# A change to a kernel

A Trainium2 kernel in raw Bass. Each change is traced through the code before it is run; then its result is given, and at the end why.

## The inputs

From the reference program:

~~~python
kernel_name = 'mk_recurrent_d2_jaxref_r8_7bb7ac'
~~~

The reference program's inputs, by name, type and shape:

~~~text
L0_attn_x: float32 [2, 1024, 128]
L0_attn_Wqkv: float32 [128, 384]
L0_attn_bqkv: float32 [384]
L0_attn_Wproj: float32 [128, 128]
L0_attn_bproj: float32 [128]
L0_ffn_norm_gamma: float32 [128]
L0_ffn_slot_norm_gamma: float32 [128]
L0_ffn_slot_embeds: float32 [8, 64, 128]
L0_ffn_w1: float32 [8, 128, 512]
L0_ffn_b1: float32 [8, 512]
L0_ffn_w2: float32 [8, 512, 128]
L0_ffn_b2: float32 [8, 128]
L1_attn_w_qkv: float32 [384, 128]
L1_attn_b_qkv: float32 [384]
L1_attn_w_out: float32 [128, 128]
L1_attn_b_out: float32 [128]
L1_ffn_wg: float32 [128, 16]
L1_ffn_bg: float32 [16]
L1_ffn_w1: float32 [16, 128, 32]
L1_ffn_b1: float32 [16, 32]
L1_ffn_w2: float32 [16, 32, 128]
L1_ffn_b2: float32 [16, 128]
L1_ffn_gamma: float32 [128]
L1_ffn_beta: float32 [128]
~~~

## The kernel

This version passes the check below. Parts that the changes do not touch are left out, as marked.

~~~python
from contextlib import ExitStack
import concourse.bass as bass
import numpy as np
from concourse import mybir
F32 = mybir.dt.float32
BF16 = mybir.dt.bfloat16
I32 = mybir.dt.int32
ALU = mybir.AluOpType
ACT = mybir.ActivationFunctionType
AX = mybir.AxisListType
P = 128
B, T, E = 2, 1024, 128
NT = B * T // P
TB = T // P
H, D = 16, 8
HG = 4
# ... lines 17 to 30 left out
BANK = 512
LN_EPS = 1e-5
NE0, SL0, HID0 = 8, 64, 512
NB0 = NE0 * SL0 // P
HC0 = HID0 // P
NE1, F1 = 16, 32
FC1 = NE1 * F1 // P
CAP = T // 2
QC = 4
QW = T // QC
ROUNDS = 15
ROUTES = 4
BURST_END = (("hid", NE0 - 1), ("hid1", 1, FC1 - 1), ("hid1", 2, FC1 - 1), ("hid1", 3, FC1 - 1))
UNITS, STEP = [], []
for half in range(2):
    first = 4 * half
# ... lines 47 to 56 left out
NU = len(UNITS)
RING = NU // 3
# ... lines 59 to 65 left out
def place(step, head, j):
    first, count = STEP[step][0], STEP[step][1]
    for u in range(first, first + count):
        for piece in UNITS[u]:
            if piece[0] == j and piece[1] == head:
                return u, piece
# ... lines 72 to 95 stand in the diff
    "xr": (0, "", (("POOL", 3.7),)), "vg": (0, "", (("POOL", 0.46),)), "add": (0, "", (("POOL", 2.6),)),
    "store": (0, "", (("SP", 4.0),)), "ldmax": (0, "", (("SP", 1.3),)), "ldexp": (0, "", (("SP", 4.0),)),
# ... lines 98 to 100 left out
def cost(what):
    kind, arg = what[0], what[1:]
# ... lines 103 to 105 left out
    if kind == "exp":
        return COLUMN * BANK, "A", (("ACT", 0.54),)
    if kind == "pv":
        return COLUMN4 * sum(place(arg[1], 0, j)[1][3] for j in STEP[arg[1]][3]), "", ()
# ... lines 110 to 116 stand in the diff
    L, c = (arg + (0, 0))[:2]
# ... lines 118 to 134 stand in the diff
        return [({"left": "high", "middle": "left", "low": "middle"}[kind],) + arg]
# ... lines 136 to 144 stand in the diff
        return [("emb",)]
    if kind == "lt":
        return [("xrT", 2 * (L // NB0) + 1), ("xrT", 2 * (L // NB0)), ("embT",)] + ([("disp", L - 2, 1)] if L >= 2 else [])
# ... lines 148 to 158 stand in the diff
        return [("hid", 2 * L + 1)]
# ... lines 160 to 182 stand in the diff
        return [("routes", ROUTES - 1)]
    if kind == "count":
# ... lines 185 to 187 left out
    if kind == "limit":
        return [("total", ROUNDS - 1)]
# ... lines 190 to 202 stand in the diff
    if kind == "ldexp":
        return [("ldmax", n)] + ([("exp", n - 2, NU - 1)] if n >= 2 else [])
# ... lines 205 to 212 left out
    if kind == "exp":
        unit = n * NU + u - RING
        return ([("shift", n), ("ldexp", n)] if u == 0 else []) + (
            [("pv",) + divmod(summed_steps(unit) - 1, NS)] if unit >= 0 else [])
# ... lines 217 to 239 left out
def streams():
# ... lines 241 to 266 stand in the diff
    made.append([("shift", n) for n in groups])
    made.append([("exp", n, u) for n in groups for u in range(NU)])
# ... lines 269 to 277 left out
def schedule():
    rows = streams()
    price, tail, users, follows = {}, {}, {}, {}
    for row in rows:
        for k, what in enumerate(row):
# ... lines 283 to 287 left out
        pe, ring, takers = price[what]
        return pe + sum(us + HOP for _, us in takers) + (LAND if takers and takers[0][0] == "SP" or what[0] == "shift" else 0.0)
    def behind(what):
        pe, ring, takers = price[what]
# ... lines 292 to 294 left out
        return max(ends, default=0.0)
    stack = list(price)
    while stack:
        what = stack[-1]
# ... lines 299 to 305 left out
    clock = dict.fromkeys(ENGINES, 0.0)
    size = {"A": 3, "D": 2}
    rings = {"A": [0.0] * 3, "D": [0.0] * 2}
# ... lines 309 to 315 stand in the diff
            what = row[-1]
            kind = what[0]
            if burst and kind != burst and (kind == "exp" or kind in GELU or kind in ("silu", "es", "lt", "lg")):
# ... lines 319 to 333 stand in the diff
        kind = what[0]
# ... lines 335 to 341 stand in the diff
            clock[engine] = end = max(clock[engine], end + HOP if pe else end) + us
# ... lines 343 to 347 left out
        if kind in GELU:
# ... lines 349 to 351 left out
CELL, UNIT, NTH = {}, {}, {}
for what in ORDER:
    if cost(what)[1] == "A":
        CELL[what] = len(CELL)
    elif cost(what)[1] == "D":
        UNIT[what] = len(UNIT)
    NTH[what] = 1 + sum(w[0] == what[0] for w in NTH)
def summed(n, step):
    return n * NS + step + 1
def refine(eng, own, src, guess, work):
    for _ in range(3):
        own.link(eng.tensor_tensor(work, guess, guess, ALU.mult))
        own.link(eng.tensor_tensor(work, work, src, ALU.mult))
        own.link(eng.tensor_scalar(work, work, -0.5, 1.5, ALU.mult, ALU.add))
        own.link(eng.tensor_tensor(guess, guess, work, ALU.mult))
def normalise(eng, src, dst, mv, scale, tiles):
    for t in tiles:
        last = eng.tensor_scalar(dst[:, t, :], src[:, t, :], mv[:, t, 0:1], scale[:, t:t + 1], ALU.subtract, ALU.mult)
    return last
# ... lines 371 to 373 left out
    def link(self, ins):
        self.n += 1
        ins.then_inc(self.sem, 1)
        self.eng.wait_ge(self.sem, self.n)
# ... lines 378 to 380 left out
def block_kernel(nc, a, out):
    ctx = ExitStack()
    with ctx:
        def sb(name, shape, dt=F32):
            return ctx.enter_context(nc.sbuf_tensor(name, shape, dt))
        def sem(name):
            return ctx.enter_context(nc.semaphore(name))
# ... lines 388 to 390 left out
        xn = sb("xn", [P, NT, E])
        xnT = sb("xnT", [P, NT * P])
        rot = sb("rot", [P, 2, T])
        gate = sb("gate", [P, NT, E])
        ident = sb("ident", [P, P])
        identb = sb("identb", [P, P], BF16)
        maskq = sb("maskq", [P, P], BF16)
        stat = sb("stat", [P, 7, 16])
        root = sb("root", [P, 2, 3, NT])
        eroot = sb("eroot", [P, 3, NB0])
        mv = sb("mv", [P, NT, 2])
# ... lines 402 to 404 left out
        wqk = sb("wqk", [P, 2, E])
        wv = sb("wv", [P, E])
        wp = sb("wp", [P, E])
        bqk = sb("bqk", [P, 2])
        bv = sb("bv", [P, 2])
        bpb = sb("bpb", [P, E])
        rope = sb("rope", [P, 2, 2, BANK])
# ... lines 412 to 421 left out
        attT = sb("attT", [P, 2, BANK])
# ... lines 423 to 425 left out
        top = sb("top", [P, 2, HG, TB])
        shift = sb("shift", [P, 2, HG, TB], BF16)
# ... lines 428 to 435 left out
        F = sb("F", [P, 9984])
        xr = F[:, 0:2048].rearrange("p (t e) -> p t e", t=NT)
        dispT = F[:, 2048:4096].rearrange("p (r t) -> p r t", r=2)
        disp = F[:, 4096:6144].rearrange("p (r i c) -> p r i c", r=2, i=TB)
        slotsT = F[:, 6144:7168].rearrange("p (b c) -> p b c", b=B)
# ... lines 441 to 443 left out
        eo = F[:, 8704:9728].rearrange("p (b k d) -> p b k d", b=B, k=NB0)
# ... lines 445 to 448 left out
        combT = F[:, 2048:4096].rearrange("p (r k c) -> p r k c", r=4, k=NB0)
        rw1 = F[:, 0:512]
        rw2 = F[:, 512:1024].rearrange("p (f d) -> p f d", f=FC1)
        spread = F[:, 1024:3072].bitcast(BF16).rearrange("p (q b f c) -> p q b f c", q=QC, b=B, f=FC1)
        rb2 = F[:, 3072:4096].rearrange("p (q b d) -> p q b d", q=QC, b=B)
        gam1 = F[:, 4096:4224]
        bet1 = F[:, 4224:4352]
        blocksum = F[:, 4352:4480]
        before = F[:, 4480:4608]
        bgb = F[:, 4608:4624]
        wg = F[:, 4624:4640]
# ... lines 460 to 463 left out
        rows = F[:, 4920:5176]
        taken = F[:, 5176:5432]
        takenb = F[:, 5432:5560].bitcast(BF16)
        hit, greater, equal, prefix, nought = (F[:, 5560 + 256 * n:5816 + 256 * n] for n in range(5))
        sc = [w.rearrange("p (t e) -> p t e", t=NT) for w in (taken, hit, greater, equal, prefix, nought)]
        rhid = F[:, 5560:9656].rearrange("p (s t) -> p s t", s=2 * FC1)
        ps = ctx.enter_context(nc.psum_tensor("ps", [P, 8, BANK], F32))
        def bank(n):
            return ps[:, n, :]
        def quarter(n, k):
            return ps[:, n, P * k:P * k + P]
# ... lines 475 to 477 left out
        s_ident, s_masks, s_rot = sem("identity_in"), sem("masks_in"), sem("rotation_in")
# ... lines 479 to 483 left out
        s_units_full = sem("units_full")
        s_units_read = [sem(f"units_read{s}") for s in range(2)]
        s_cells_full, s_cells_read = sem("cells_full"), sem("cells_read")
        s_stat, s_norm, s_xr = sem("row_moments"), sem("normed"), sem("soft_xr")
        s_embstat, s_emb = sem("slot_moments"), sem("soft_emb")
        s_summed, s_high, s_left, s_middle, s_low = (sem(w) for w in ("summed", "high", "less_high", "middle", "low"))
# ... lines 490 to 495 left out
        s_colmax, s_colsum, s_diag, s_rowmax, s_rsum = sem("column_max"), sem("column_sum"), sem("column_scaled"), sem("row_max"), sem("row_scale")
        s_silu = sem("gate_ready")
        s_logit, s_es, s_route, s_count = sem("logits"), sem("logit_exps"), sem("route"), sem("count")
        s_limit, s_taken, s_lnstat, s_ln = sem("limit"), sem("taken"), sem("z_moments"), sem("z_scaled")
# ... lines 500 to 503 left out
        def _(sp):
# ... lines 505 to 514 left out
            for what in ORDER:
# ... lines 516 to 549 left out
                elif kind == "shift":
                    n, = arg
                    sp.wait_ge(s_cells_read, CELL[what] + 1)
                    for part in range(2):
                        sp.dma_start(qop[KR + part:KR + part + 1, n % 2, :, :],
                                     shiftT[HG * TB * part:HG * TB * part + HG * TB, :]).then_inc(s_shift_in[n % 2], 16)
# ... lines 556 to 568 stand in the diff
                elif kind == "ldwB":
                    last = UNIT["proj", 0, 3]
                    sp.wait_ge(s_units_read[last % 2], last // 2 + 1)
# ... lines 572 to 578 stand in the diff
                        sp.dma_start(dst, a[name]).then_inc(s_f1, 16)
                elif kind == "res":
                    c, = arg
                    b, half = divmod(c, 2)
# ... lines 583 to 587 left out
        def _(pool):
# ... lines 589 to 593 left out
            for what in ORDER:
# ... lines 595 to 601 stand in the diff
                    L, c, n = arg
                    pool.wait_ge(s_summed, NTH["sum", L, c, n])
                    pool.wait_ge(s_high, NTH["high", L, c, n])
                    pool.tensor_tensor(rope[:, 0, n, :], rope[:, 0, n, :], third[:, c % 2, n, 0, :],
                                       ALU.subtract).then_inc(s_left, 1)
                elif kind == "low":
                    L, c, n = arg
                    pool.wait_ge(s_left, NTH["left", L, c, n])
# ... lines 610 to 621 stand in the diff
                    for k in range(NB0):
                        last = pool.tensor_scalar(semb[:, k, :], semb[:, k, :], eroot[:, 1, k:k + 1], None, ALU.mult)
                    own.link(last)
                    pool.tensor_tensor(semb, semb, gam0[:, 1:2, :].to_broadcast([P, NB0, E]), ALU.mult).then_inc(s_emb, 1)
                elif kind == "xr":
# ... lines 627 to 633 stand in the diff
                    pool.tensor_tensor(xr[:, four, :], xr[:, four, :], gam0[:, 0:1, :].to_broadcast([P, 4, E]),
                                       ALU.mult).then_inc(s_xr, 1)
# ... lines 636 to 642 left out
                elif kind == "mask":
                    n, step = arg
                    first, number = STEP[step][0], STEP[step][1]
                    slot = first % RING
# ... lines 647 to 667 left out
                elif kind == "add":
                    L, c = arg
                    four = slice(4 * c, 4 * c + 4)
                    unit = UNIT["proj", L, c]
# ... lines 672 to 675 left out
                elif kind == "diag":
                    u, = arg
                    pool.wait_ge(s_colsum, NTH["diag", u])
# ... lines 679 to 691 stand in the diff
                                    (identb, "identb", s_masks), (maskq, "maskq", s_masks),
                                    (wp, "wp0", s_wB), (bpb, "bpb0", s_wB), (bv, "bv", s_bv)):
                act.dma_start(dst[:], a[name]).then_inc(done, 16)
            for what in ORDER:
                kind, arg = what[0], what[1:]
                at = 4 + CELL.get(what, 0) % 3
# ... lines 698 to 728 left out
                elif kind == "disp":
                    u, half = arg
                    act.wait_ge(s_cells_full, CELL[what] + 1)
                    act.activation(disp[:, u % 2, 4 * half:4 * half + 4, :].rearrange("p i c -> p (i c)"), bank(at), ACT.Copy
# ... lines 733 to 740 stand in the diff
                    act.wait_ge(s_cells_full, CELL[what] + 1)
                    if e >= 4:
                        act.wait_ge(s_units_full, UNIT["eo", (e - 4) // 2] + 1)
# ... lines 744 to 746 left out
                elif kind == "lg":
# ... lines 748 to 753 left out
                    last.then_inc(s_units_read[pair // 2], 1)
                elif kind == "ct":
                    t, = arg
# ... lines 757 to 775 stand in the diff
                    c = arg[1]
                    act.wait_ge(s_cells_full, CELL[what] + 1)
                    act.wait_ge(s_bv, 16)
                    act.activation(attT[:, c % 2, :], bank(at), ACT.Identity, bias=bv[:, arg[0]:arg[0] + 1]).then_inc(s_cells_read, 1)
                elif kind == "es":
                    act.wait_ge(s_logit, 1)
                    act.activation(sc[1], sc[0], ACT.Exp).then_inc(s_es, 1)
                elif kind == "hid1":
# ... lines 784 to 790 stand in the diff
                    n, u = arg
                    act.wait_ge(s_cells_full, CELL[what] + 1)
# ... lines 793 to 814 left out
        def _(dve):
# ... lines 816 to 860 left out
            for what in ORDER:
# ... lines 862 to 864 left out
                if kind == "stat":
                    L, c = arg
                    kinds, four = slice(0, 1 if L else 2), slice(4 * c, 4 * c + 4)
# ... lines 868 to 873 left out
                    if L == 0:
                        own.link(dve.reciprocal(root[:, 1, 0, four], root[:, 0, 0, four]))
# ... lines 876 to 901 stand in the diff
                        dve.memset(kop[64:KM, r], 1.0).then_inc(s_ones, 1)
# ... lines 903 to 943 left out
                elif kind == "heads":
                    L, b = arg
                    n = NG * L + GB * b + GB - 1
# ... lines 947 to 961 stand in the diff
                    routes(arg[0])
                elif kind == "rT":
                    dve.wait_ge(s_units_full, unit + 1)
# ... lines 965 to 994 left out
                elif kind == "offs":
                    dve.wait_ge(s_units_full, unit + 1)
                    dve.tensor_scalar(need[:, :], bank(pair)[:, 0:1], -1.0, float(CAP), ALU.mult, ALU.add
                                      ).then_inc(s_units_read[pair // 2], 1)
                    dve.wait_ge(s_units_read[pair // 2], unit // 2 + 1)
                    own.link(dve.scalar_tensor_tensor(equal, prefix, need[:, :], equal, ALU.is_le, ALU.mult))
# ... lines 1001 to 1016 stand in the diff
                elif kind == "max":
# ... lines 1018 to 1022 left out
                    dst = maxes[:, heads:heads + 2]
                    if pattern < 4:
                        src, dst = both, dst[:, :, 4 + pattern, 0]
                    elif pattern < 6:
                        i = 2 + 4 * (pattern - 4)
                        src, dst = both.rearrange("p h (n c) -> p h n c", n=2), dst[:, :, i:i + 2, 1]
# ... lines 1029 to 1041 left out
        def _(pe):
            def mm(out_, lhsT, rhs, first=True, last=True):
                return pe.matmul(out_, lhsT, rhs, start=first, stop=last)
            for what in ORDER:
                kind, arg = what[0], what[1:]
                cell, unit = CELL.get(what, 0), UNIT.get(what, 0)
                at, pair = 4 + cell % 3, 2 * (unit % 2)
                if what in CELL:
                    wait(pe, s_cells_read, cell - 2)
                if what in UNIT:
                    wait(pe, s_units_read[unit % 2], unit // 2)
# ... lines 1053 to 1059 stand in the diff
                elif kind == "v":
                    L, c = arg
                    pe.wait_ge(s_cells_read, CELL["xT", L, c] + 1)
                    pe.wait_ge(s_wA, 48 * (L + 1))
                    for k in range(4):
                        t = 4 * c + k
# ... lines 1066 to 1077 stand in the diff
                    for k in range(4):
                        last = pe.transpose(quarter(at, k), xr[:, 4 * c + k, :], ident[:, :])
                    last.then_inc(s_cells_full, 1)
                elif kind == "embT":
                    pe.wait_ge(s_emb, 1)
                    for k in range(NB0):
                        last = pe.transpose(quarter(at, k), semb[:, k, :], ident[:, :])
                    last.then_inc(s_cells_full, 1)
                elif kind == "lt":
# ... lines 1087 to 1091 left out
                elif kind == "disp":
                    u, half = arg
                    pe.wait_ge(s_diag, NTH["diag", u])
                    for k in range(4):
                        i = 4 * half + k
# ... lines 1097 to 1110 stand in the diff
                    last.then_inc(s_cells_full, 1)
                elif kind == "eo":
                    k, = arg
                    pe.wait_ge(s_cells_read, CELL["hid", 2 * k + 1] + 1)
                    for b in range(B):
                        for c in range(HC0):
                            for e in (2 * k, 2 * k + 1):
                                low = SL0 * (e % 2)
# ... lines 1119 to 1129 left out
                elif kind == "ct":
                    t, = arg
                    exped = UNIT["lg", t // 2]
                    pe.wait_ge(s_units_read[exped % 2], exped // 2 + 1)
                    for k in range(NB0):
# ... lines 1135 to 1149 stand in the diff
                    pe.wait_ge(s_heads, NTH["heads", L, c // 2])
# ... lines 1151 to 1154 left out
                elif kind == "proj":
                    L, c = arg
                    pe.wait_ge(s_wB, 32 * (L + 1))
                    pe.wait_ge(s_cells_read, CELL["attT", L, c] + 1)
                    for k in range(4):
# ... lines 1160 to 1169 stand in the diff
                    flat = two_banks(pair).rearrange("p n c -> p (n c)")
                    for i in range(TB):
# ... lines 1172 to 1181 left out
                elif kind == "hid1":
# ... lines 1183 to 1185 left out
                    mm(bank(at), rw1[:, P * f:P * f + P], xnT[:, BANK * c:BANK * c + BANK], True, False)
                    for j in range(2):
# ... lines 1188 to 1202 stand in the diff
                    pe.wait_ge(s_mload[r], 32 * (n // 2 + 1))
                    pe.wait_ge(s_masks, 32)
# ... lines 1205 to 1264 left out
    row = np.arange(P)
# ... lines 1266 to 1270 left out
    unit = np.arange(P)
# ... lines 1272 to 1275 left out
    unit = 1 << np.arange(2 * ROUNDS - 2, -1, -2)
# ... lines 1277 to 1281 left out
    for L in range(2):
# ... lines 1283 to 1307 left out
    rb2 = np.zeros((QC, B, NE1, QC, B, E), np.float32)
# ... lines 1309 to 1328 left out
~~~

## The check

Each version is built for the chip and then run in the instruction-level simulator with its race detector on. The run must end, and the outputs must be finite and agree with the reference within bounds. A version can fail by a data race, a semaphore race, a deadlock, NaN or inf, wrong values, a read of memory that it has not written, or a refusal by the build. The simulator fills memory that was never written with NaN and refuses most reads of bytes that still belong to an earlier tile.

## Change 1, to the kernel above

~~~diff
--- before.py
+++ after.py
@@ -72,24 +72,25 @@
 def summed_steps(unit):
     n, u = divmod(unit, NU)
     return n * NS + next(k for k in range(NS) if u < STEP[k][0] + STEP[k][1]) + 1
-HOP, TILING, COLUMN, COLUMN4, LAND = 0.2, 0.1, 0.000425, 0.0017, 4.0
+HOP, TILING, COLUMN, COLUMN4, LAND, SLACK = 0.2, 0.1, 0.000425, 0.0017, 4.0, 0.0
+SHAPE, STAY = {"max": "rows", "pv": "columns", "eo": "halves"}, 10.0
 ENGINES = ("PE", "ACT", "DVE", "POOL", "SP")
 GELU = ("hid", "hid1")
 COST = {
-    "xT": (0.46, "A", (("ACT", 0.6),)), "v": (0.9, "A", (("ACT", 0.6),)), "qk": (1.75, "D", (("DVE", 4.5),)),
+    "xT": (0.46, "A", (("ACT", 0.6),)), "v": (0.9, "A", (("ACT", 0.6),)), "qk": (0.88, "D", (("DVE", 2.25),)),
     "xrT": (0.46, "A", (("ACT", 0.6),)), "embT": (0.46, "A", (("ACT", 0.6),)),
     "lt": (1.75, "D", (("DVE", 1.25), ("ACT", 1.3))), "disp": (0.46, "A", (("ACT", 0.6),)),
-    "slot": (1.88, "A", (("ACT", 0.3),)), "hid": (1.04, "A", (("ACT", 1.5),)), "eo": (1.7, "D", (("DVE", 0.43),)),
+    "slot": (0.92, "A", (("ACT", 0.25),)), "hid": (1.04, "A", (("ACT", 1.5),)), "eo": (1.7, "D", (("DVE", 0.43),)),
     "lg": (1.72, "D", (("DVE", 1.25), ("ACT", 1.8))), "ct": (0.49, "A", (("ACT", 0.6),)),
-    "mix": (3.68, "A", (("ACT", 1.5),)), "attT": (0.5, "A", (("ACT", 0.6),)), "proj": (0.95, "D", (("DVE", 0.7),)),
-    "wg": (3.5, "D", (("DVE", 1.7),)), "rT": (0.9, "D", (("DVE", 1.7),)), "total": (0.25, "D", (("DVE", 0.9),)),
+    "mix": (0.92, "A", (("ACT", 0.37),)), "attT": (0.5, "A", (("ACT", 0.6),)), "proj": (0.95, "D", (("DVE", 0.7),)),
+    "wg": (0.9, "D", (("DVE", 0.3),)), "logit": (0, "", (("DVE", 0.9),)), "rT": (0.9, "D", (("DVE", 1.7),)), "total": (0.25, "D", (("DVE", 0.9),)),
     "offs": (0.5, "D", (("DVE", 1.7),)), "hid1": (1.08, "A", (("ACT", 0.7),)),
-    "z": (4.47, "D", (("DVE", 0.7),)), "shift": (0.15, "A", (("ACT", 0.3),)), "out": (0.48, "A", (("ACT", 0.3),)),
+    "z": (1.12, "D", (("DVE", 0.3),)), "shift": (0.15, "A", (("ACT", 0.3),)), "out": (0.48, "A", (("ACT", 0.3),)),
     "stat": (0, "", (("DVE", 2.8),)), "embstat": (0, "", (("DVE", 9.5),)),
     "emb": (0, "", (("POOL", 6.0),)),
     "diag": (0, "", (("DVE", 0.2), ("POOL", 2.0))), "rs": (0, "", (("DVE", 0.2),)), "heads": (0, "", (("DVE", 1.0), ("POOL", 2.0))),
     "routes": (0, "", (("DVE", 2.3),)), "count": (0, "", (("DVE", 1.7),)), "limit": (0, "", (("DVE", 2.2),)),
-    "lnstat": (0, "", (("DVE", 2.8),)), "ln": (0, "", (("POOL", 8.2),)), "top": (0, "", (("DVE", 0.3), ("POOL", 0.5))),
+    "lnstat": (0, "", (("DVE", 2.8),)), "lnroot": (0, "", (("POOL", 2.4),)), "ln": (0, "", (("POOL", 1.6),)), "top": (0, "", (("DVE", 0.3), ("POOL", 0.5))),
     "high": (0, "", (("ACT", 0.63),)), "middle": (0, "", (("ACT", 0.63),)), "silu": (0, "", (("ACT", 3.7),)),
     "es": (0, "", (("ACT", 0.4),)), "pvout": (0, "", (("ACT", 0.6),)),
     "sum": (0, "", (("POOL", 1.27),)), "left": (0, "", (("POOL", 1.16),)), "low": (0, "", (("POOL", 1.16),)),
@@ -110,7 +111,9 @@
     if kind == "mask":
         return 0, "", (("POOL", 0.16 * STEP[arg[1]][1] * len(STEP[arg[1]][4])),)
     if kind == "norm":
-        return 0, "", (("POOL", 5.5) if arg[0] else ("DVE", 4.0),)
+        return 0, "", (("POOL", 0.8) if arg[0] else ("DVE", 0.42),)
+    if kind == "root":
+        return 0, "", (("POOL", 2.4) if arg[0] else ("DVE", 2.3),)
     return COST[kind]
 def needs(what):
     kind, arg = what[0], what[1:]
@@ -118,17 +121,19 @@
     n, u = L, c
     if kind == "stat":
         return [("add", 0, c)] if L else []
+    if kind == "root":
+        return [("stat", L, c)]
     if kind == "norm":
-        return [("stat", L, c)]
+        return [("root", L, c)]
     if kind == "xT":
-        return [("norm", L, c)]
+        return [("norm", L, c, 3)]
     if kind == "v":
         return [("xT", L, c)] + ([("vg", 4 * (c // 2) + 3), ("ldwA",)] if L else [])
     if kind == "qk":
         before = (L, c - 1) if c else (L - 1, 3)
-        return [("v", L, c)] + ([("low",) + before + (n,) for n in range(2)] if before[0] >= 0 else [])
+        return [("v", L, c)] + ([("low",) + before + (arg[2],)] if before[0] >= 0 else [])
     if kind == "sum":
-        return [("qk", L, c)]
+        return [("qk",) + arg]
     if kind == "high":
         return [("sum",) + arg] + ([("store", L, c - 2)] if c >= 2 else [("store", 0, c + 2)] if L else [])
     if kind in ("left", "middle", "low"):
@@ -136,9 +141,9 @@
     if kind == "store":
         return [("low", L, c, 0), ("low", L, c, 1)]
     if kind == "xr":
-        return [("norm", 0, L)]
+        return [("norm", 0, L, 3)]
     if kind == "xrT":
-        return [("xr", L), ("qk", 0, L)]
+        return [("xr", L), ("qk", 0, L, 1)]
     if kind == "emb":
         return [("embstat",)]
     if kind == "embT":
@@ -148,11 +153,11 @@
     if kind == "diag":
         return [("lt", L)] + ([("disp", L - 2, 1)] if L >= 2 else [])
     if kind == "disp":
-        return [("diag", L)] + ([("slot", L - 2)] if L >= 2 else [])
+        return [("diag", L)] + ([("slot", L - 2, 1)] if L >= 2 else [])
     if kind == "slot":
         return [("disp", L, 1)]
     if kind == "ldw":
-        return [("slot", B * NB0 - 1)] + ([("eo", (L - 4) // 2)] if L >= 4 else [])
+        return [("slot", B * NB0 - 1, 1)] + ([("eo", (L - 4) // 2)] if L >= 4 else [])
     if kind == "hid":
         return [("ldw", L)] + ([("eo", (L - 4) // 2)] if L >= 4 else [])
     if kind == "eo":
@@ -160,23 +165,25 @@
     if kind == "lg":
         return [("eo", NB0 - 1)] + ([("ct", 2 * L - 3)] if L >= 2 else [])
     if kind == "ct":
-        return [("lg", L // 2)] + ([("mix", L // 4 - 1)] if L >= 4 else [])
+        return [("lg", L // 2)] + ([("mix", L - 4)] if L >= 4 else [])
     if kind == "rs":
         return [("lg", 2 * L + 1)]
     if kind == "mix":
-        return [("rs", L), ("ct", 4 * L + 3)]
+        return [("rs", L // 4), ("ct", L)]
     if kind == "silu":
-        return [("ln", 2 * c), ("ln", 2 * c + 1)] if L else [("mix", 2 * c + 1)]
+        return [("ln", 2 * c, 3), ("ln", 2 * c + 1, 3)] if L else [("mix", TB * c + TB - 1)]
     if kind == "ldwA":
-        return [("qk", 0, 3)]
+        return [("qk", 0, 3, 1)]
     if kind == "ldwB":
         return [("proj", 0, 3)]
     if kind == "ldf1":
-        return [("mix", 3)]
+        return [("mix", NT - 1)]
     if kind == "wg":
-        return [("xT", 1, c) for c in range(4)] + [("ldf1",)]
+        return [("xT", 1, L), ("ldf1",)]
+    if kind == "logit":
+        return [("wg", 3)]
     if kind == "es":
-        return [("wg",)]
+        return [("logit",)]
     if kind == "routes":
         return [("routes", L - 1)] if L else [("es",)]
     if kind == "rT":
@@ -190,13 +197,15 @@
     if kind == "offs":
         return [("limit",)]
     if kind == "hid1":
-        return [("offs",)] + ([("z", L - 2)] if L >= 2 else [])
+        return [("offs",)] + ([("z", L - 2, 3)] if L >= 2 else [])
     if kind == "z":
         return [("hid1", L, FC1 - 1)]
     if kind == "lnstat":
-        return [("z", L)]
+        return [("z", L, 3)]
+    if kind == "lnroot":
+        return [("lnstat", L)]
     if kind == "ln":
-        return [("lnstat", L)]
+        return [("lnroot", L)]
     if kind == "ldmax":
         return [("store", n // NG, 2 * (n // GB % 2) + 1), ("store", n // NG, 2 * (n // GB % 2))] + (
             [("max", n - 2, NM - 1)] if n >= 2 else [])
@@ -241,26 +250,29 @@
     made = []
     for L in range(2):
         for c in range(4):
-            made.append([("stat", L, c), ("norm", L, c), ("xT", L, c), ("v", L, c), ("qk", L, c)])
+            made.append([("stat", L, c), ("root", L, c)] + [("norm", L, c, k) for k in range(4)] + [
+                ("xT", L, c), ("v", L, c), ("qk", L, c, 0), ("qk", L, c, 1)])
             made += [[(kind, L, c, n) for kind in ("sum", "high", "left", "middle", "low")] for n in range(2)]
         made.append([("store", L, c) for c in range(4)])
     made += [[("xr", c), ("xrT", c)] for c in range(4)]
     made.append([("embstat",), ("emb",), ("embT",)])
     made.append([("lt", u) for u in range(B * NB0)])
     made.append([("diag", u) for u in range(B * NB0)])
-    made.append([w for u in range(B * NB0) for w in (("disp", u, 0), ("disp", u, 1), ("slot", u))])
+    made.append([w for u in range(B * NB0) for w in (("disp", u, 0), ("disp", u, 1), ("slot", u, 0), ("slot", u, 1))])
     made.append([("ldw", e) for e in range(NE0)])
     made.append([("hid", e) for e in range(NE0)])
     made.append([("eo", k) for k in range(NB0)])
     made.append([("lg", p) for p in range(NT // 2)])
     made.append([("ct", t) for t in range(NT)])
-    made.append([w for m in range(4) for w in (("rs", m), ("mix", m))])
+    made.append([("rs", m) for m in range(4)])
+    made.append([("mix", t) for t in range(NT)])
     made.append([("silu", L, b) for L in range(2) for b in range(B)])
     made += [[("ldwA",)], [("ldwB",)], [("ldf1",)]]
-    made.append([("wg",), ("es",)] + [("routes", n) for n in range(ROUTES)] + [("rT",)] + [
+    made.append([("wg", c) for c in range(4)] + [("logit",), ("es",)] + [("routes", n) for n in range(ROUTES)] + [("rT",)] + [
         w for k in range(ROUNDS) for w in (("count", k), ("total", k))] + [("limit",), ("offs",)])
     made.append([("hid1", c, f) for c in range(4) for f in range(FC1)])
-    made += [[("z", c), ("lnstat", c), ("ln", c)] for c in range(4)]
+    made.append([("z", c, k) for c in range(4) for k in range(4)])
+    made += [[("lnstat", c), ("lnroot", c)] + [("ln", c, k) for k in range(4)] for c in range(4)]
     groups = range(2 * NG)
     made += [[("ldmax", n) for n in groups], [("ldexp", n) for n in groups], [("vg", n) for n in groups]]
     made.append([w for n in groups for w in [("max", n, u) for u in range(NM)] + [("top", n)]])
@@ -309,7 +321,7 @@
     waiting = [row[::-1] for row in rows]
     tiling, burst = None, None
     while any(waiting):
-        ready, placed = [], None
+        ready = []
         for row in waiting:
             if not row or any(w not in done for w in needs(row[-1])):
                 continue
@@ -319,15 +331,20 @@
                 continue
             pe, ring, takers = price[what]
             at = max([done[w] + HOP for w in needs(what)], default=0.0)
-            if not pe and at <= max(clock["PE"], clock[takers[0][0]]):
-                placed = (at, what, row)
-                break
             if ring:
                 at = max(at, rings[ring][-size[ring]] + HOP)
             ready.append((at, what, row))
-        if placed is None:
-            now = [r for r in ready if r[0] <= clock["PE"] and price[r[1]][0]]
-            placed = max(now, key=lambda r: tail[r[1]]) if now else min(ready, key=lambda r: (r[0], -tail[r[1]]))
+        now = [r for r in ready if r[0] <= clock["PE"]]
+        idle = [r for r in now if not price[r[1]][0] and clock[price[r[1]][2][0][0]] <= clock["PE"] + SLACK]
+        turn = max(now, key=lambda r: tail[r[1]], default=None)
+        fed = [r for r in now if price[r[1]][0]]
+        alike = lambda r: STAY if SHAPE.get(r[1][0], "whole") == tiling else 0.0
+        if idle:
+            placed = max(idle, key=lambda r: tail[r[1]])
+        elif turn:
+            placed = turn if not fed or not price[turn[1]][0] else max(fed, key=lambda r: tail[r[1]] + alike(r))
+        else:
+            placed = min(ready, key=lambda r: (r[0], -tail[r[1]]))
         at, what, row = placed
         row.pop()
         order.append(what)
@@ -335,7 +352,7 @@
         pe, ring, takers = price[what]
         end = at
         if pe:
-            shape = {"max": "rows", "pv": "columns", "eo": "halves"}.get(kind, "whole")
+            shape = SHAPE.get(kind, "whole")
             clock["PE"] = end = max(clock["PE"], at) + pe + (TILING if shape != tiling else 0.0)
             tiling = shape
         for engine, us in takers:
@@ -556,13 +573,13 @@
                 elif kind == "ldw":
                     e, = arg
                     if e < 4:
-                        sp.wait_ge(s_cells_full, CELL["slot", B * NB0 - 1] + 1)
+                        sp.wait_ge(s_cells_full, CELL["slot", B * NB0 - 1, 1] + 1)
                     else:
                         sp.wait_ge(s_units_full, UNIT["eo", (e - 4) // 2] + 1)
                     sp.dma_start(w1s[:, e % 4, :], a["w1_0"][:, e, :]).then_inc(s_we[e % 4], 16)
                     sp.dma_start(w2s[:, e % 4], a["w2_0"][:, e]).then_inc(s_we[e % 4], 16)
                 elif kind == "ldwA":
-                    last = UNIT["qk", 0, 3]
+                    last = UNIT["qk", 0, 3, 1]
                     sp.wait_ge(s_units_read[last % 2], last // 2 + 1)
                     for dst, name in ((wqk, "wqk1"), (wv, "wv1"), (bqk, "bqk1")):
                         sp.dma_start(dst[:], a[name]).then_inc(s_wA, 16)
@@ -572,7 +589,7 @@
                     for dst, name in ((wp, "wp1"), (bpb, "bpb1")):
                         sp.dma_start(dst[:], a[name]).then_inc(s_wB, 16)
                 elif kind == "ldf1":
-                    sp.wait_ge(s_cells_read, CELL["mix", 3] + 1)
+                    sp.wait_ge(s_cells_read, CELL["mix", NT - 1] + 1)
                     for dst, name in ((wg, "wg"), (bgb, "bgb"), (rw1, "rw1"), (rw2, "rw2"), (rb1, "rb1"), (rb2, "rb2"),
                                       (gam1, "gam1"), (bet1, "bet1"), (blocksum, "blocksum"), (before, "before"),
                                       (rank, "rank"), (steps, "steps"), (spread, "spread")):
@@ -595,7 +612,7 @@
                 kind, arg = what[0], what[1:]
                 if kind == "sum":
                     L, c, n = arg
-                    unit = UNIT["qk", L, c]
+                    unit = UNIT["qk", L, c, n]
                     pool.wait_ge(s_units_read[unit % 2], unit // 2 + 1)
                     pool.tensor_tensor(rope[:, 0, n, :], rope[:, 0, n, :], rope[:, 1, n, :], ALU.add).then_inc(s_summed, 1)
                 elif kind == "left":
@@ -610,12 +627,13 @@
                     pool.wait_ge(s_middle, NTH["middle", L, c, n])
                     pool.tensor_tensor(third[:, c % 2, n, 2, :], rope[:, 0, n, :], third[:, c % 2, n, 1, :],
                                        ALU.subtract).then_inc(s_low, 1)
+                elif kind == "root" and arg[0]:
+                    L, c = arg
+                    pool.wait_ge(s_stat, NTH["stat", L, c])
+                    refine(pool, own, *(root[:, 0, n, 4 * c:4 * c + 4] for n in range(3)))
                 elif kind == "norm" and arg[0]:
-                    L, c = arg
-                    four = slice(4 * c, 4 * c + 4)
-                    pool.wait_ge(s_stat, NTH["stat", L, c])
-                    refine(pool, own, *(root[:, 0, n, four] for n in range(3)))
-                    normalise(pool, x, xn, mv, root[:, 0, 1, :], range(4 * c, 4 * c + 4)).then_inc(s_norm, 1)
+                    L, c, k = arg
+                    normalise(pool, x, xn, mv, root[:, 0, 1, :], range(4 * c + k, 4 * c + k + 1)).then_inc(s_norm, 1)
                 elif kind == "emb":
                     pool.wait_ge(s_embstat, 1)
                     refine(pool, own, *(eroot[:, n, :] for n in range(3)))
@@ -627,7 +645,7 @@
                     c, = arg
                     four = slice(4 * c, 4 * c + 4)
                     pool.wait_ge(s_f0, 48)
-                    pool.wait_ge(s_norm, NTH["norm", 0, c])
+                    pool.wait_ge(s_norm, NTH["norm", 0, c, 3])
                     for t in range(4 * c, 4 * c + 4):
                         last = pool.tensor_scalar(xr[:, t, :], xn[:, t, :], root[:, 1, 1, t:t + 1], None, ALU.mult)
                     own.link(last)
@@ -679,13 +697,15 @@
                     pool.tensor_scalar(dispT[:, u % 2, :], dispT[:, u % 2, :], stat[:, 3, u:u + 1], None, ALU.mult
                                        ).then_inc(s_diag, 1)
                 elif kind == "ln":
+                    c, k = arg
+                    t = 4 * c + k
+                    own.link(normalise(pool, gate, gate, mv, root[:, 0, 1, :], range(t, t + 1)))
+                    own.link(pool.tensor_tensor(gate[:, t, :], gate[:, t, :], gam1, ALU.mult))
+                    pool.tensor_tensor(gate[:, t, :], gate[:, t, :], bet1, ALU.add).then_inc(s_ln, 1)
+                elif kind == "lnroot":
                     c, = arg
-                    four = gate[:, 4 * c:4 * c + 4, :]
                     pool.wait_ge(s_lnstat, NTH["lnstat", c])
                     refine(pool, own, *(root[:, 0, n, 4 * c:4 * c + 4] for n in range(3)))
-                    own.link(normalise(pool, gate, gate, mv, root[:, 0, 1, :], range(4 * c, 4 * c + 4)))
-                    own.link(pool.tensor_tensor(four, four, gam1.unsqueeze(1).to_broadcast([P, 4, E]), ALU.mult))
-                    pool.tensor_tensor(four, four, bet1.unsqueeze(1).to_broadcast([P, 4, E]), ALU.add).then_inc(s_ln, 1)
         @block.scalar
         def _(act):
             for dst, name, done in ((ident, "ident", s_ident), (wqk, "wqk0", s_wA), (wv, "wv0", s_wA), (bqk, "bqk0", s_wA),
@@ -733,8 +753,9 @@
                                    ).then_inc(s_cells_read, 1)
                 elif kind == "slot":
                     b, k = divmod(arg[0], NB0)
+                    first = P * k + SL0 * arg[1]
                     act.wait_ge(s_cells_full, CELL[what] + 1)
-                    act.activation(slotsT[:, b, P * k:P * k + P], quarter(at, 0), ACT.Copy).then_inc(s_cells_read, 1)
+                    act.activation(slotsT[:, b, first:first + SL0], bank(at)[:, 0:SL0], ACT.Copy).then_inc(s_cells_read, 1)
                 elif kind == "hid":
                     e, = arg
                     act.wait_ge(s_f0, 48)
@@ -757,19 +778,16 @@
                     act.wait_ge(s_cells_full, CELL[what] + 1)
                     act.activation(combT[:, t % 4].rearrange("p k c -> p (k c)"), bank(at), ACT.Copy).then_inc(s_cells_read, 1)
                 elif kind == "mix":
-                    m, = arg
-                    act.wait_ge(s_rsum, NTH["rs", m])
+                    t, = arg
+                    act.wait_ge(s_rsum, NTH["rs", t // 4])
                     act.wait_ge(s_cells_full, CELL[what] + 1)
-                    for k in range(4):
-                        t = 4 * m + k
-                        last = act.activation(gate[:, t, :], quarter(at, k), ACT.Copy, scale=stat[:, 4, t:t + 1])
-                    last.then_inc(s_cells_read, 1)
+                    act.activation(gate[:, t, :], quarter(at, 0), ACT.Copy, scale=stat[:, 4, t:t + 1]).then_inc(s_cells_read, 1)
                 elif kind == "silu":
                     L, b = arg
                     if L:
-                        act.wait_ge(s_ln, max(NTH["ln", 2 * b], NTH["ln", 2 * b + 1]))
+                        act.wait_ge(s_ln, max(NTH["ln", 2 * b, 3], NTH["ln", 2 * b + 1, 3]))
                     else:
-                        act.wait_ge(s_cells_read, CELL["mix", 2 * b + 1] + 1)
+                        act.wait_ge(s_cells_read, CELL["mix", TB * b + TB - 1] + 1)
                     eight = gate[:, TB * b:TB * b + TB, :]
                     act.activation(eight, eight, ACT.Silu).then_inc(s_silu, 1)
                 elif kind == "attT":
@@ -784,7 +802,7 @@
                     c, f = arg
                     act.wait_ge(s_cells_full, CELL[what] + 1)
                     if c >= 2:
-                        act.wait_ge(s_units_full, UNIT["z", c - 2] + 1)
+                        act.wait_ge(s_units_full, UNIT["z", c - 2, 3] + 1)
                     act.activation(rhid[:, FC1 * (c % 2) + f, :], bank(at), ACT.Gelu, bias=rb1[:, f:f + 1]
                                    ).then_inc(s_cells_read, 1)
                 elif kind == "exp":
@@ -876,26 +894,26 @@
                         own.link(dve.tensor_tensor(root[:, 1, 0, four], root[:, 1, 0, four], mv[:, four, 1], ALU.mult))
                         own.link(dve.tensor_scalar(root[:, 1, 0, four], root[:, 1, 0, four], 1e-24 / E, None, ALU.max))
                     guess(root[:, kinds, 1, four], root[:, kinds, 0, four]).then_inc(s_stat, 1)
-                elif kind == "norm" and arg[0] == 0:
+                elif kind == "root" and arg[0] == 0:
                     L, c = arg
                     four = slice(4 * c, 4 * c + 4)
                     dve.wait_ge(s_stat, NTH["stat", L, c])
                     refine(dve, own, *(root[:, :, n, four] for n in range(3)))
-                    normalise(dve, x, xn, mv, root[:, 0, 1, :], range(4 * c, 4 * c + 4)).then_inc(s_norm, 1)
+                elif kind == "norm" and arg[0] == 0:
+                    L, c, k = arg
+                    normalise(dve, x, xn, mv, root[:, 0, 1, :], range(4 * c + k, 4 * c + k + 1)).then_inc(s_norm, 1)
                 elif kind == "qk":
-                    L, c = arg
+                    L, c, n = arg
                     dve.wait_ge(s_units_full, unit + 1)
                     dve.wait_ge(s_rot, 16)
+                    if L or c:
+                        dve.wait_ge(s_low, NTH[("low", L, c - 1, n) if c else ("low", 0, 3, n)])
                     half = P // 2
                     span = slice(BANK * (c % 2), BANK * (c % 2) + BANK)
-                    for n in range(2):
-                        if L or c:
-                            dve.wait_ge(s_low, NTH[("low", L, c - 1, n) if c else ("low", 0, 3, n)])
-                        dve.scalar_tensor_tensor(rope[:, 0, n, :], bank(pair + n), bqk[:, n:n + 1], rot[:, 0, span],
-                                                 ALU.add, ALU.mult)
-                        for src, dst in ((slice(half, P), slice(0, half)), (slice(0, half), slice(half, P))):
-                            last = dve.scalar_tensor_tensor(rope[dst, 1, n, :], ps[src, pair + n, :], bqk[src, n:n + 1],
-                                                            rot[src, 1, span], ALU.add, ALU.mult)
+                    dve.scalar_tensor_tensor(rope[:, 0, n, :], bank(pair), bqk[:, n:n + 1], rot[:, 0, span], ALU.add, ALU.mult)
+                    for src, dst in ((slice(half, P), slice(0, half)), (slice(0, half), slice(half, P))):
+                        last = dve.scalar_tensor_tensor(rope[dst, 1, n, :], ps[src, pair, :], bqk[src, n:n + 1],
+                                                        rot[src, 1, span], ALU.add, ALU.mult)
                     last.then_inc(s_units_read[pair // 2], 1)
                 elif kind == "embstat":
                     for r in range(2):
@@ -947,15 +965,17 @@
                     dve.wait_ge(s_cells_read, CELL["out", n, 1] + 1)
                     dve.reciprocal(rden[:, :, :, :], raw[:, :, :, :, D]).then_inc(s_rden, 1)
                 elif kind == "wg":
-                    logit, row = sc[0], stat[:, 6, :]
-                    wide = [P, NT, NE1]
+                    c, = arg
                     dve.wait_ge(s_units_full, unit + 1)
-                    ins = dve.tensor_tensor(logit, bank(pair)[:, 0:NT * NE1].rearrange("p (t e) -> p t e", t=NT),
-                                            bgb.unsqueeze(1).to_broadcast(wide), ALU.add)
-                    ins.then_inc(s_units_read[pair // 2], 1)
-                    dve.wait_ge(s_units_read[pair // 2], unit // 2 + 1)
-                    own.link(dve.tensor_reduce(row, logit, AX.X, ALU.max))
-                    dve.tensor_tensor(logit, logit, row.unsqueeze(2).to_broadcast(wide), ALU.subtract).then_inc(s_logit, 1)
+                    dve.tensor_tensor(sc[0][:, 4 * c:4 * c + 4, :], bank(pair)[:, 0:4 * NE1].rearrange("p (t e) -> p t e", t=4),
+                                      bgb.unsqueeze(1).to_broadcast([P, 4, NE1]), ALU.add).then_inc(s_units_read[pair // 2], 1)
+                elif kind == "logit":
+                    row = stat[:, 6, :]
+                    for c in range(4):
+                        made = UNIT["wg", c]
+                        dve.wait_ge(s_units_read[made % 2], made // 2 + 1)
+                    own.link(dve.tensor_reduce(row, sc[0], AX.X, ALU.max))
+                    dve.tensor_tensor(sc[0], sc[0], row.unsqueeze(2).to_broadcast([P, NT, NE1]), ALU.subtract).then_inc(s_logit, 1)
                 elif kind == "routes":
                     if arg[0] == 0:
                         dve.wait_ge(s_es, 1)
@@ -1001,16 +1021,15 @@
                     own.link(dve.tensor_tensor(taken, greater, equal, ALU.add))
                     dve.tensor_scalar(takenb, taken, -1.0, None, ALU.add).then_inc(s_taken, 1)
                 elif kind == "z":
-                    c, = arg
+                    t = 4 * arg[0] + arg[1]
                     dve.wait_ge(s_units_full, unit + 1)
-                    dve.tensor_tensor(gate[:, 4 * c:4 * c + 4, :], xn[:, 4 * c:4 * c + 4, :],
-                                      bank(pair).rearrange("p (t e) -> p t e", t=4), ALU.add
-                                      ).then_inc(s_units_read[pair // 2], 1)
+                    dve.tensor_tensor(gate[:, t, :], xn[:, t, :], quarter(pair, 0), ALU.add).then_inc(s_units_read[pair // 2], 1)
                 elif kind == "lnstat":
                     c, = arg
-                    made = UNIT["z", c]
                     four = slice(4 * c, 4 * c + 4)
-                    dve.wait_ge(s_units_read[made % 2], made // 2 + 1)
+                    for k in range(4):
+                        made = UNIT["z", c, k]
+                        dve.wait_ge(s_units_read[made % 2], made // 2 + 1)
                     moments(gate, bnst, mv, range(4 * c, 4 * c + 4))
                     own.link(dve.tensor_scalar(root[:, 0, 0, four], mv[:, four, 1], LN_EPS, None, ALU.add))
                     guess(root[:, 0, 1, four], root[:, 0, 0, four]).then_inc(s_lnstat, 1)
@@ -1053,7 +1072,7 @@
                 if kind == "xT":
                     L, c = arg
                     pe.wait_ge(s_ident, 16)
-                    pe.wait_ge(s_norm, NTH["norm", L, c])
+                    pe.wait_ge(s_norm, NTH["norm", L, c, 3])
                     for k in range(4):
                         last = pe.transpose(quarter(at, k), xn[:, 4 * c + k, :], ident[:, :])
                     last.then_inc(s_cells_full, 1)
@@ -1066,12 +1085,10 @@
                         last = mm(quarter(at, k), xnT[:, P * t:P * t + P], wv[:, :])
                     last.then_inc(s_cells_full, 1)
                 elif kind == "qk":
-                    L, c = arg
+                    L, c, n = arg
                     pe.wait_ge(s_cells_read, CELL["xT", L, c] + 1)
                     pe.wait_ge(s_wA, 48 * (L + 1))
-                    for n in range(2):
-                        last = mm(bank(pair + n), wqk[:, n, :], xnT[:, BANK * c:BANK * c + BANK])
-                    last.then_inc(s_units_full, 1)
+                    mm(bank(pair), wqk[:, n, :], xnT[:, BANK * c:BANK * c + BANK]).then_inc(s_units_full, 1)
                 elif kind == "xrT":
                     c, = arg
                     pe.wait_ge(s_xr, NTH["xr", c])
@@ -1097,14 +1114,15 @@
                         last = pe.transpose(quarter(at, k), dispT[:, u % 2, P * i:P * i + P], ident[:, :])
                     last.then_inc(s_cells_full, 1)
                 elif kind == "slot":
-                    u, = arg
+                    u, half = arg
                     pe.wait_ge(s_cells_read, CELL["disp", u, 1] + 1)
                     for i in range(TB):
-                        last = mm(quarter(at, 0), xr[:, u // NB0 * TB + i, :], disp[:, u % 2, i, :], i == 0, i == TB - 1)
+                        last = mm(bank(at)[:, 0:SL0], xr[:, u // NB0 * TB + i, :], disp[:, u % 2, i, SL0 * half:SL0 * half + SL0],
+                                  i == 0, i == TB - 1)
                     last.then_inc(s_cells_full, 1)
                 elif kind == "hid":
                     e, = arg
-                    pe.wait_ge(s_cells_read, CELL["slot", B * NB0 - 1] + 1)
+                    pe.wait_ge(s_cells_read, CELL["slot", B * NB0 - 1, 1] + 1)
                     pe.wait_ge(s_we[e % 4], 32 * (e // 4 + 1))
                     for c in range(HC0):
                         last = mm(quarter(at, c), w1s[:, e % 4, P * c:P * c + P], slotsT[:, :, SL0 * e:SL0 * e + SL0])
@@ -1135,15 +1153,13 @@
                         last = pe.transpose(quarter(at, k), comb[:, t // 2 % 2, t % 2, P * k:P * k + P], ident[:, :])
                     last.then_inc(s_cells_full, 1)
                 elif kind == "mix":
-                    m, = arg
+                    t, = arg
                     for k in range(NB0):
                         made = UNIT["eo", k]
                         pe.wait_ge(s_units_read[made % 2], made // 2 + 1)
-                    pe.wait_ge(s_cells_read, CELL["ct", 4 * m + 3] + 1)
-                    for j in range(4):
-                        t = 4 * m + j
-                        for k in range(NB0):
-                            last = mm(quarter(at, j), combT[:, t % 4, k, :], eo[:, t // TB, k, :], k == 0, k == NB0 - 1)
+                    pe.wait_ge(s_cells_read, CELL["ct", t] + 1)
+                    for k in range(NB0):
+                        last = mm(quarter(at, 0), combT[:, t % 4, k, :], eo[:, t // TB, k, :], k == 0, k == NB0 - 1)
                     last.then_inc(s_cells_full, 1)
                 elif kind == "attT":
                     L, c = arg
@@ -1160,10 +1176,12 @@
                         last = mm(quarter(pair, k), attT[:, c % 2, P * k:P * k + P], wp[:, :])
                     last.then_inc(s_units_full, 1)
                 elif kind == "wg":
-                    pe.wait_ge(s_cells_read, max(CELL["xT", 1, c] for c in range(4)) + 1)
+                    c, = arg
+                    pe.wait_ge(s_cells_read, CELL["xT", 1, c] + 1)
                     pe.wait_ge(s_f1, 16 * 13)
-                    for t in range(NT):
-                        last = mm(bank(pair)[:, NE1 * t:NE1 * t + NE1], xnT[:, P * t:P * t + P], wg)
+                    for k in range(4):
+                        t = 4 * c + k
+                        last = mm(bank(pair)[:, NE1 * k:NE1 * k + NE1], xnT[:, P * t:P * t + P], wg)
                     last.then_inc(s_units_full, 1)
                 elif kind == "rT":
                     pe.wait_ge(s_route, 1)
@@ -1188,15 +1206,13 @@
                         last = mm(bank(at)[:, QW * j:QW * j + QW], spread[:, 2 * (c % 2) + j, c // 2, f, :], takenb, False, j == 1)
                     last.then_inc(s_cells_full, 1)
                 elif kind == "z":
-                    c, = arg
+                    c, k = arg
                     pe.wait_ge(s_cells_read, CELL["hid1", c, FC1 - 1] + 1)
-                    for k in range(4):
-                        b, i = divmod(4 * c + k, TB)
-                        for f in range(FC1):
-                            mm(quarter(pair, k), rhid[:, FC1 * (c % 2) + f, P * k:P * k + P], rw2[:, f, :], f == 0, False)
-                        q, half = divmod(i, 2)
-                        last = mm(quarter(pair, k), taken[:, P * half:P * half + P], rb2[:, q, b, :], False, True)
-                    last.then_inc(s_units_full, 1)
+                    b, i = divmod(4 * c + k, TB)
+                    for f in range(FC1):
+                        mm(quarter(pair, 0), rhid[:, FC1 * (c % 2) + f, P * k:P * k + P], rw2[:, f, :], f == 0, False)
+                    q, half = divmod(i, 2)
+                    mm(quarter(pair, 0), taken[:, P * half:P * half + P], rb2[:, q, b, :], False, True).then_inc(s_units_full, 1)
                 elif kind == "max":
                     n, u = arg
                     r, heads, pieces, diagonal = n % 2, (2 * (u % 2), 2 * (u % 2) + 1), PATTERN[u // 2], u // 2 >= 7
~~~

### Trace

**1. Hunks in order.**
- Constants and COST: SLACK, SHAPE and STAY are new; `logit` and `lnroot` join COST, and `root` gets its own branch in `cost`.
- `needs`: `norm` gets k 0..3, `qk` gets n, `slot` gets half, `mix` is per tile, `wg` per c, `z` and `ln` per (c,k).
- `streams`: rows carry the new items; `rs` and `mix` split, and `z` is one row.
- `schedule`: a different choice rule.
- SP: `ldw`, `ldwA` and `ldf1` wait on new keys.
- Pool: `sum`, `root`, `norm`, `xr`, `ln`, `lnroot`.
- ACT: `slot`, `mix`, `silu`, `hid1`.
- DVE: `root`, `norm`, `qk`, `wg`, `logit`, `z`, `lnstat`.
- PE: `xT`, `qk`, `slot`, `hid`, `mix`, `wg`, `z`. Banks are 4..6 (cells) and 0..3 (unit pairs).

**2. Scheduler.** Can it emit an item before its inputs? A row is skipped if `any(w not in done for w in needs(row[-1]))`, so ORDER stays topological. `turn` is None only if `now` is empty; then the `min(ready...)` branch runs. `idle` is a subset of `now`. `fed` is used only when `turn` itself has PE cost, so it is non-empty. Could a burst empty `ready`? A `hid` burst holds back exp, hid1, silu, es, lt, lg; hid(e) needs ldw(e) and eo((e-4)//2), none held. The first `hid1` burst covers c=0,1. Then hid1(2,0) needs z(0,3), which is not held. No empty choice appears.

**3. Deadlock.** Each engine walks ORDER, so a wait is safe if it names an earlier item. Ring waits (`cell - 2`, `unit // 2`) name earlier items. For the changed waits: mix(t) waits on ct(t), on rs(t//4), and on eo(k) through ct, lg and eo(NB0-1). The possible loop is at m=1: mix(4) needs rs(1), which needs lg(3), which needs ct(3), which needs lg(1). ct(4) needs mix(0), which needs rs(0) and lg(1). At the end, ct(15) needs mix(11), which needs rs(2) and lg(5). No cycle.

**4. Shared `s_norm`.** DVE raises it for L=0 and Pool for L=1, now 16 times each. Can a layer-1 increment satisfy xT(0,3)'s wait? norm(1,0,0) leads back through root, stat(1,0) and add(0,0). The needs of add are left out. On the printed side mix(7) goes back through eo, hid and slot(7,1) to lt(7), which needs xrT(3), hence norm(0,3,3). How add joins mix is not printed; the split moves neither end of that link. Within L=0 rows may interleave, for example norm(0,0,0), norm(0,1,0), but NTH follows ORDER and the DVE queue is strict FIFO. The NTH of k=3 is above those of k=0..2 of its row.

**5. `root` apart from `norm`.** Is the scale visible to norm? Each `refine` operation passes through `own.link`, which waits on its own completion. The Pool wait on `s_stat` moved to root(1,c), which precedes all norm(1,c,k) on the same queue. Another chunk's refine uses other `four` columns. `xr` reads `root[:, 1, 1, t]` after `NTH["norm", 0, c, 3]`, later than DVE's refine. Covered.

**6. `qk` by n.** qk(0,0,0) might be unit 0 and qk(0,0,1) unit 1: banks 0 and 2, each read through `bank(pair)`. DVE writes `rope[:, 0, n]` and `rope[:, 1, n]`; sum waits on `UNIT["qk", L, c, n]`. For reuse, qk(0,1,0) waits for low(0,0,0), which follows middle, left, high and sum of n=0, so all readers of that n are finished. qk(1,0,n) waits for low(0,3,n), and `needs` names it with `arg[2]`.
Can xrT overwrite xnT before n=1 reads it? xrT needs `("qk", 0, L, 1)`, and its ACT write waits for a later PE completion; matmuls complete in program order, as the Trainium skill's TensorE page states.
ldwA overwrites wqk, wv, bqk after qk(0,3,1). qk(0,3,n) needs low(0,2,n), hence qk(0,2,n), and so on; qk(0,3,0) is earlier in its row and every v(0,c) earlier still. DVE's FIFO covers the bqk reads.

**7. `slot` halves.** Output is `[128,64]` in `bank(at)[:, 0:SL0]`, eight matmuls, start at i=0. ACT writes slotsT at `P*k + 64*half`: u=0 gives 0..63 and 64..127; u=7 gives b=1, 384..447 and 448..511. All 512 columns of both batches are written. disp(u) overwrites `disp[:, u%2]` after slot(u-2,1) on PE, enforced by the row, and ACT waits for disp(u)'s later cell. hid and ldw wait for slot(7,1), the last.

**8. `mix` per tile.** combT has four slots. ct(4) rewrites slot 0; needs name mix(0), earlier on PE, and ACT waits for ct(4)'s full count, so mix(0)'s reads are complete. ct(15) reuses mix(11)'s slot. Only quarter 0 is written and read. silu(0,b) waits on mix(7) or mix(15). ldf1, which overwrites combT and more, waits for mix(15) read, the end of its row.

**9. `wg` and `logit`.** Each wg(c) writes 64 columns and DVE reads 64. It waits for `CELL["xT", 1, c]` and `s_f1` at 208, 13 loads of 16. sc[0] lies at F 5176..5431; spread, rb2 and gam1 end below it. Does logit see four writes? It waits on `s_units_read[made % 2]` at `made // 2 + 1` for all four c. The reduce is linked before the subtraction. es waits for `s_logit`, raised once.
Could unit counts be met by ACT's lt or lg increments instead? Unit U+2 cannot start on PE before U is read, so every value belongs to one unit.

**10. `z`, `lnstat`, `ln`.** z(c,k) takes one quarter: four rhid matmuls plus one of taken with rb2, start only at f=0. For c=3, k=3: b=1, i=7, q=3, half=1, as formerly computed. hid1(2,f) rewrites rhid slots 0..3; ACT waits for `UNIT["z", 0, 3] + 1`, past all z(0,k). lnstat waits for four unit reads. lnroot waits for `s_lnstat`, then ln(c,k) follows on the same Pool queue after linked refinement. The gate normalise and multiply are linked, the last add raises `s_ln`, and silu(1,b) waits for the larger k=3 count. `gate[:, t, :]`, gam1 and bet1 are all [128,128] in SBUF, legal for Pool.

**11. Old keys in omitted lines.** Every printed use of qk, slot, mix, wg, z, norm and ln keys has the new arity. Unprinted lines cannot be judged here.

**12. Weighing.** No fault is found. The riskiest new access is the split qk writing rope while the other n is in flight; `dve.wait_ge(s_low, NTH[...n])` closes it, with xrT's need on `("qk", 0, L, 1)` beside it. The remaining doubt is an order-only hazard in unprinted code exposed by the new schedule. The forecast is a pass.

Verdict before the run: it passes the check (chance of passing: 85 in 100).

### Result

The version failed with a data race.

~~~text
RaceCondition: Single-core race (core 0)
READ(ident) without proper synchronization with prior op WRITE(ident) that updates identity_in to 16, but this READ only waited on identity_in >= 0. The prior op is SDMA packets on HWDGE queue of Activation (qActDynamicHW) engines 0,1,2,3,4,5,6,7,8,9,10,11,12,13,14,15 (#0 on engine 0).
Prior Instruction I-1360 : ACT DMACopy out=[dt.float32@ident_set:[[128, 128], [1, 128]]] in=[dt.float32@in_ident_set:[[128, 128], [1, 128]]] queue=qActDynamicHW mode=Copy oob_is_err=True cce_op=AluOpType.bypass single_packet=False ant_dge_precooked=True  update:S[identity_in]+=16
Current Instruction I-5240 :  PE Matmult wait:S[soft_emb]>=1 out=[dt.float32@ps_set+2048:[[4096, 128], [1, 128]]] in=[dt.float32@ident_set:[[128, 128], [1, 128]], dt.float32@F_set+7168:[[9984, 128], [1, 128]]] start_tensor_calc=True stop_tensor_calc=True is_transpose=True tile_size=(128, 128) tile_position=(0, 0) 
~~~

## Trying a fix

The message sets PE's transpose in `embT` (it waits on `soft_emb` >= 1 and reads `F_set+7168`) against ACT's load of `ident`, which raises `identity_in` by 16. PE has waited on that semaphore for 0 only. The `embT` branch waits for `s_emb` alone; `pe.wait_ge(s_ident, 16)` stands in `xT`. `needs` ties `embT` to `emb`, and that to `embstat`, never to any `xT`. The old order evidently put an `xT` first on PE. The new rule for choosing `placed` in `schedule` lets `embT` precede all of them, so nothing orders the load before the read. The repair supplies the wait in `embT` itself: a new need would only bind the order again. `xrT` needs `("qk", 0, L, 1)`, behind its `xT`; `disp` and `ct` come behind `lt`, which needs `xrT`. They need no wait of their own.

~~~diff
--- before.py
+++ after.py
@@ -1097,4 +1097,5 @@
                     last.then_inc(s_cells_full, 1)
                 elif kind == "embT":
+                    pe.wait_ge(s_ident, 16)
                     pe.wait_ge(s_emb, 1)
                     for k in range(NB0):
~~~

The count 16 is the one that `xT` uses, and ACT issues the load of `ident` before it walks `ORDER`, so the wait closes the race and cannot deadlock. It changes neither `ORDER` nor any count. The risk is a second wait that the old order supplied, in an unprinted branch. Pool's `emb` reads `gam0` without a printed wait on `s_f0`, yet it ran before this transpose without a report. A pass is more likely than not. Chance of passing: 77 in 100.

The patched version passed the check.

The pass confirms that `embT` lacked its own wait for `ident`; the patched version was not run on a chip. The patch cures the fault and adds no order beyond the load that the transpose reads. It leaves `ORDER` and the split of the change as they were. The cause says "never to any `xT`", but what `needs` returns for `embstat` stands in no printed line, so that part is likely only.

## Why change 1 failed

The rule is that a wait on a one-time load protects only what is ordered after that wait: what its engine issues later, and what other engines do behind a semaphore that such work raises. `ORDER` takes its order from `needs` and from the prices, and the load of `ident` is no item there. Before the change, as far as the printed lines show, `embT` was protected only by its place behind an `xT` on PE.

The former scheduler took the first row whose item without PE work was ready, and the `stat` rows stand ahead. The new one takes `max(idle, key=lambda r: tail[r[1]])`. If that puts `embstat` first on DVE (the code of `tail` is left out), the prices put `embT` ready near 9.5 + 0.2 + 6.0 + 0.2 = 15.9. `xT` of chunk 0 then comes after 9.5 + 2.8 + 2.3 + 4 × 0.42 = 16.28, before hops.

The Trainium skill's DMA page says that data has landed only when the full 16 is waited for. Harm on a chip is unclear: a load on all 16 engines that comes behind that of `ident` and is awaited elsewhere might cover it indirectly, and such waits are left out.

The trace in hindsight. No step visited `embT`. Step 2 asked whether ORDER stays topological under `needs` and whether a choice could come up empty, and took `needs` to cover what the engines rely on. The load of `ident` is no item there.

The printed code showed the gap. The row `[("embstat",), ("emb",), ("embT",)]` names no `xT`, no printed need links it to one, and the PE branch of `embT` reads `ident[:, :]` behind one printed wait, on `s_emb`. Comparing the old first-row `break` with the new `max` over tails, and adding the prices of the two chains, would have raised the inversion, though the tail values are not printed.

Step 12 is false in "No fault is found" and in its forecast of a pass. It placed the remaining doubt in "unprinted code", while the faulty read was in printed lines. It ranked the split `qk` as riskiest, although the choice rule could reorder items of different rows against each other. Step 3 checked waits for cycles, not for waits missing once items swap places. The patched version adds that wait.

To carry over. When a change alters the rule that orders instructions on an engine, list each one-time load wait on that engine and check that every reader either waits itself or has a forced dependency on an item that does.
